# A change to a kernel

A Trainium2 kernel in raw Bass. Each change is traced through the code before it is run; then its result is given, and at the end why.

## The inputs

The reference program's inputs, by name, type and shape:

~~~text
dense_ctx: float32 [512, 16]
ids: int32 [512, 39]
tbl_0: float32 [1000, 16]
tbl_1: float32 [12500, 16]
tbl_2: float32 [1000, 16]
tbl_3: float32 [12500, 16]
tbl_4: float32 [12500, 16]
tbl_5: float32 [12500, 16]
tbl_6: float32 [125000, 16]
tbl_7: float32 [1250, 16]
tbl_8: float32 [125000, 16]
tbl_9: float32 [12500, 16]
tbl_10: float32 [1250, 16]
tbl_11: float32 [12500, 16]
tbl_12: float32 [125000, 16]
tbl_13: float32 [12500, 16]
tbl_14: float32 [1000, 16]
tbl_15: float32 [125000, 16]
tbl_16: float32 [125000, 16]
tbl_17: float32 [1000, 16]
tbl_18: float32 [1250, 16]
tbl_19: float32 [1250, 16]
tbl_20: float32 [125000, 16]
tbl_21: float32 [1000, 16]
tbl_22: float32 [125000, 16]
tbl_23: float32 [12500, 16]
tbl_24: float32 [125000, 16]
tbl_25: float32 [12500, 16]
tbl_26: float32 [1250, 16]
tbl_27: float32 [12500, 16]
tbl_28: float32 [12500, 16]
tbl_29: float32 [1000, 16]
tbl_30: float32 [1000, 16]
tbl_31: float32 [12500, 16]
tbl_32: float32 [125000, 16]
tbl_33: float32 [1000, 16]
tbl_34: float32 [1000, 16]
tbl_35: float32 [12500, 16]
tbl_36: float32 [1250, 16]
tbl_37: float32 [12500, 16]
tbl_38: float32 [125000, 16]
W_top1: float32 [272, 512]
b_top1: float32 [512]
W_top2: float32 [512, 256]
b_top2: float32 [256]
W_top3: float32 [256, 1]
L0_rec_W0: float32 [1521, 128]
L0_rec_W1: float32 [4992, 128]
~~~

## The kernel

This version passes the check below. Parts that the changes do not touch are left out, as marked.

~~~python
from contextlib import ExitStack
import concourse.bass as bass
from concourse import mybir
F32 = mybir.dt.float32
F32R = mybir.dt.float32r
BF16 = mybir.dt.bfloat16
F16 = mybir.dt.float16
I32 = mybir.dt.int32
ALU = mybir.AluOpType
ACT = mybir.ActivationFunctionType
P = 128
B, NF, D, O = 512, 39, 16, 128
CTX, H1, H2 = 16, 512, 256
TILE = 128
TILES = B // TILE
PAIRS = NF * (NF + 1) // 2
KT = -(-PAIRS // P)
REM = PAIRS - (KT - 1) * P
LEAP = 32
R = 3 * NF
COLS = 512
GROUPS = TILE * D // COLS
GB = COLS // D
BB = P // D
SUB = GB // BB
HALVES = 2
HB = BB // HALVES
HP = P // HALVES
MX = NF + 1
SELS = KT + 1
GS = TILES * GROUPS
M1, M2 = H1 // P, H2 // P
STEP = KT
BACK = STEP - 1
ROWS0 = 2 * NF
TURNED = R + BACK
EARLY = 32
CHUNKS = 4
NR = 9
NL = 2
NE = 2
CH = GS * CHUNKS
LOOK_P = 125
LOOK_T = 2
LOOK_S = 8
MID_S = 10
PARTS = 3
UNREAD = 8
def tiles_of(i):
    return (0,) if i == 0 else (2 * i - 1, 2 * i)
def right_index(c):
    return c // CHUNKS * (CHUNKS - 1) + max(c % CHUNKS - 1, 0)
def right_chunk(rc):
    return rc // (CHUNKS - 1) * CHUNKS + 1 + rc % (CHUNKS - 1)
def turns_first(q):
    return q % GROUPS == GROUPS - 1 and q < GS - 1
L2_SHARE = 6
def layer2_part(c):
    t, i = c // (GROUPS * CHUNKS) - 1, c % (GROUPS * CHUNKS) - (CHUNKS + 1)
    if t < 0 or t == TILES - 1 or i < 0:
        return None
    m0 = i * L2_SHARE
    return (t, m0, min(m0 + L2_SHARE, NF)) if m0 < NF else None
def mlp_tile(q):
    return q // GROUPS - 1 if q % GROUPS == GROUPS - 1 and q >= GROUPS else None
def turn_entries():
    tile = [[("tile", t, b) for b in range(4)] for t in range(TILES)]
    e = [[("e", q, 0)] for q in range(GS)]
    z = [[("z", q, j) for j in range(SUB)] for q in range(GS)]
    out = tile[0]
    for q in range(GS):
        out = out + (tile[q // GROUPS + 1] if turns_first(q) else []) + (z[q - 1] if q else []) + e[q]
    return out + z[GS - 1]
def field(m):
    return (m - BACK) % NF
def cin_tower(nc, A, out):
    ctx = ExitStack()
    with ctx:
        def sb(name, shape, dt=F32):
            return ctx.enter_context(nc.sbuf_tensor(name, shape, dt))
        def sem(name):
            return ctx.enter_context(nc.semaphore(name))
        def windows(ap, offset, *dims):
            return bass.AP(ap.tensor, ap.offset + offset, [ap.ap[0]] + [list(d) for d in dims])
# ... lines 85 to 87 left out
        looked = [look + mid, look]
        def in_banks(t):
            ends = [0, NL1, NL1 + NM][:len(looked) - t + 1]
            cuts = sorted(set(range(0, ends[-1], 4)) | set(ends))
            return [(n0 // 4, n0 % 4 * TILE, n0, n1) for n0, n1 in zip(cuts, cuts[1:])]
        def gathered(t, f0, f1):
            return sum(1 for f in range(f0, f1) if t >= LOOK_T or f not in looked[t])
        ident = sb("ident", [P, P])
# ... lines 96 to 105 left out
        wt1_ctx = sb("wt1_ctx", [CTX, H1])
        wt2 = sb("wt2", [P, M1, H2])
        wt3 = sb("wt3", [P, M2])
        b1 = sb("b1", [P, M1])
        b2 = sb("b2", [P, M2])
        ctx_t = sb("ctx_t", [CTX, B])
        ids = sb("ids", [P, TILES, NF], I32)
        emb = sb("emb", [P, NE, NF * D])
        ext = sb("ext", [P, D, TURNED])
        turned_room = [sb(f"turned{p}", [P, GROUPS, COLS]) for p in range(2)]
        turned = [there[0:TURNED, :, :] for there in turned_room]
        left = [sb(f"left{p}", [R, COLS]) for p in range(NL)]
        prod0 = [sb(f"prod0{p}", [ROWS0, COLS]) for p in range(2)]
        right_all = sb("right", [P, NR * 2, COLS])
        right = [right_all[:, 2 * p:2 * p + 2, :] for p in range(NR)]
        x1_sb = [sb(f"x1_sb{p}", [P, SUB, O]) for p in range(2)]
        diag = [sb(f"diag{p}", [P, SUB, HB, MX]) for p in range(2)]
        z_all = sb("z_sb", [P, 2, MX, TILE])
        z_sb = [z_all[:, p] for p in range(2)]
# ... lines 125 to 140 left out
        from_ctx = sb("from_ctx", [P, M1, B])
# ... lines 142 to 159 left out
        w0_parts = sb("w0_parts", [P, KT, 2, O], F32R)
        place_all = sb("place", [P, 3, STEP * R], F32R)
        place = [place_all[:, p, :] for p in range(3)]
        bank = [ctx.enter_context(nc.psum_tensor(f"bank{n}", [P, 512], F32)) for n in range(8)]
        ps_x = bank[0:2]
        ps_turn = bank[2:5]
        ps_mlp = bank[5]
        ps_left = bank[6:8]
        ps_place = [bank[n][0:R, :].rearrange("r (k h o) -> r k h o", k=2, o=O) for n in range(4)]
        ps_look_ids = bank[4:8]
        ps_look = bank[4:6]
        ps_mid = bank[6]
        ps_fields = bank[0]
        ps_ctx = bank[1]
        ps_last1 = [bank[n][:, 0:TILE] for n in (6, 7, 0, 1)]
        ps_last2 = bank[2:2 + M2]
        ps_last_y = bank[4]
        turn_order = turn_entries()
        def turn_bank(*entry):
            return ps_turn[turn_order.index(entry) % 3]
        def x_bank(q):
            return ps_x[q % 2]
        s_ids = sem("s_ids")
        s_look_tbl = sem("s_look_tbl")
# ... lines 184 to 197 left out
        s_look_ids_sb = sem("s_look_ids_sb")
        s_look_hot = sem("s_look_hot")
        s_look = sem("s_look")
        s_look_emb = sem("s_look_emb")
# ... lines 202 to 205 left out
        s_ctx_in = sem("s_ctx_in")
# ... lines 207 to 215 left out
        s_ones = sem("s_ones")
        s_gather_early = [sem(f"s_gather_early{t}") for t in range(TILES)]
        s_gather = [sem(f"s_gather{t}") for t in range(TILES)]
        s_ext = sem("s_ext")
        s_turn = sem("s_turn")
        s_turned_a = sem("s_turned_a")
        s_turned_d = sem("s_turned_d")
        s_left_in = [sem(f"s_left_in{p}") for p in range(NL)]
        s_right_in = [sem(f"s_right_in{p}") for p in range(NR)]
        s_left_ps = sem("s_left_ps")
        s_shift = sem("s_shift")
        s_left_first = sem("s_left_first")
        s_prod = sem("s_prod")
        s_l1 = sem("s_l1")
        s_x1 = sem("s_x1")
        s_m = sem("s_m")
        s_diag = sem("s_diag")
        s_z = sem("s_z")
        s_z_sb = sem("s_z_sb")
        s_r2 = sem("s_r2")
        s_r2_sb = sem("s_r2_sb")
        s_ctx = sem("s_ctx")
        s_from_ctx = sem("s_from_ctx")
# ... lines 239 to 244 left out
        s_y_sb = sem("s_y_sb")
# ... lines 246 to 248 left out
        def _(sp):
            sp.dma_start(ids[:, :, :], A["ids"].rearrange("(t p) f -> p t f", p=P)).then_inc(s_ids, 16)
            sp.dma_start(ident[:, :], A["ident"]).then_inc(s_ident, 16)
            sp.dma_start(sel[:, :, :], A["sel"][0:NF, :, :].bitcast(BF16)).then_inc(s_sel, 16)
            sp.dma_start(w0, A["w0"].rearrange("p k o -> p (k o)")).then_inc(s_w0, 16)
            sp.dma_start(w0_mirror, A["w0_mirror"].rearrange("p k o -> p (k o)")).then_inc(s_w0, 16)
            for n, f in enumerate(look):
                sp.dma_start(look_tbl[:, n, :, :], A[f"tbl_{f}"].rearrange("(p s) d -> p s d", s=LOOK_S)).then_inc(s_look_tbl, 16)
            for n, f in enumerate(mid):
                sp.dma_start(mid_tbl[:, n, :, :], A[f"tbl_{f}"].rearrange("(p s) d -> p s d", s=MID_S)).then_inc(s_mid_tbl, 16)
            sp.dma_start(wt1_ctx[:, :], A["wt1_ctx"]).then_inc(s_ctx_in, 16)
            sp.dma_start(ctx_t[:, :], A["ctx_t"]).then_inc(s_ctx_in, 16)
            sp.dma_start(b1[:, :], A["b1"]).then_inc(s_ctx_in, 16)
            sp.dma_start(w1[:, :, :], A["w1"]).then_inc(s_w1, 16)
            sp.dma_start(wt1[:, :, :], A["wt1"]).then_inc(s_wt, 16)
            sp.dma_start(wt2[:, :, :], A["wt2"]).then_inc(s_wt, 16)
            sp.dma_start(wt3[:, :], A["wt3"]).then_inc(s_wt, 16)
            sp.dma_start(b2[:, :], A["b2"]).then_inc(s_wt, 16)
            def load_left(q):
                t, g = divmod(q, GROUPS)
                if q > NL:
                    sp.wait_ge(s_left_ps, q - NL)
                for i in range(3):
                    sp.dma_start(left[q % NL][i * NF:(i + 1) * NF, :],
                                 turned[t % 2][BACK + STEP * i:BACK + STEP * i + NF, g, :],
                                 ).then_inc(s_left_in[q % NL], 16)
            def load_right(c):
                q, i = divmod(c, CHUNKS)
                t, g = divmod(q, GROUPS)
                rc = right_index(c)
                if rc >= NR:
                    sp.wait_ge(s_l1, right_chunk(rc - NR) + 1)
                for n, k in enumerate(tiles_of(i)):
                    sp.dma_start(right[rc % NR][0:R, n, :], turned[t % 2][k:k + R, g, :]).then_inc(s_right_in[rc % NR], 16)
            for q in range(GS):
                if q % GROUPS == 0:
                    sp.wait_ge(s_turned_a, 2 * (q // GROUPS + 1))
                    sp.wait_ge(s_turned_d, 2 * (q // GROUPS + 1))
                if q > 0:
                    load_left(q)
                for i in range(1, CHUNKS):
                    load_right(q * CHUNKS + i)
            sp.wait_ge(s_y_sb, TILES)
            sp.dma_start(out.rearrange("b o -> o b"), y_sb[:, :]).then_inc(s_out, 16)
            sp.wait_ge(s_out, 16)
        @block.gpsimd
        def _(pool):
            nc.gpsimd.iota(number_i[:, :], pattern=[[0, 1]], base=0, channel_multiplier=1).then_inc(s_look_first, 1)
            nc.gpsimd.iota(look_first[:, 0:1], pattern=[[0, 1]], base=0, channel_multiplier=LOOK_S).then_inc(s_look_first, 1)
            nc.gpsimd.iota(look_first[:, 1:2], pattern=[[0, 1]], base=0, channel_multiplier=MID_S).then_inc(s_look_first, 1)
            nc.gpsimd.iota(places_i, pattern=[[1, STEP * R]], base=0, channel_multiplier=0).then_inc(s_places, 1)
            pool.wait_ge(s_ids, 16)
            for t in range(TILES):
                if t >= NE:
                    pool.wait_ge(s_ext, 3 * (t - NE + 1))
                for f in range(NF):
                    if gathered(t, f, f + 1) == 0:
                        continue
                    nc.gpsimd.indirect_dma_start(
                        out=emb[:, t % NE, f * D:(f + 1) * D], out_offset=None, in_=A[f"tbl_{f}"],
                        in_offset=bass.IndirectOffsetOnAxis(ap=ids[:, t, f:f + 1], axis=0),
                    ).then_inc(s_gather_early[t] if f < EARLY else s_gather[t], 16)
        def take_turned(copy, t, b):
            return copy(turned[t % 2][:, :, :].rearrange("r g (j d b) -> r d (g j) b", d=D, b=HB)[:, b * 4:(b + 1) * 4, :, :],
                        turn_bank("tile", t, b)[0:TURNED, :].rearrange("r (d n b) -> r d n b", d=4, b=HB))
        @block.scalar
        def _(act):
            def extend(t, f0, f1):
                fields = emb[:, t % NE, :].rearrange("p (f d) -> p d f", d=D)
                thrice = ext[:, :, BACK:TURNED].rearrange("p d (i f) -> p i d f", i=3)
                nc.scalar.copy(thrice[:, :, :, f0:f1], fields[:, :, f0:f1].unsqueeze(1).to_broadcast([P, 3, D, f1 - f0]),
                               ).then_inc(s_ext, 1)
            def extend_early(t):
                if t:
                    act.wait_ge(s_turn, 4 * t)
                if t < LOOK_T:
                    act.wait_ge(s_look_emb, sum(len(looked[u]) for u in range(t + 1)))
                act.wait_ge(s_gather_early[t], 16 * gathered(t, 0, EARLY))
                extend(t, 0, EARLY)
            def extend_late(t):
                act.wait_ge(s_gather[t], 16 * gathered(t, EARLY, NF))
                extend(t, EARLY, NF)
                nc.scalar.copy(ext[:, :, 0:BACK], emb[:, t % NE, :].rearrange("p (f d) -> p d f", d=D)[:, :, NF - BACK:NF],
                               ).then_inc(s_ext, 1)
            def take_turned_a(t):
                for b in (0, 2):
                    act.wait_ge(s_turn, 4 * t + b + 1)
                    take_turned(nc.scalar.copy, t, b).then_inc(s_turned_a, 1)
            def take_left(q):
                act.wait_ge(s_left_in[q % NL], 48 * ((q + 1) // NL))
                if q >= 2:
                    act.wait_ge(s_prod, (q - 1) * CHUNKS)
                nc.scalar.copy(ps_left[q % 2][0:R, :], left[q % NL][0:R, :]).then_inc(s_left_ps, 1)
            def take_x1(q):
                act.wait_ge(s_l1, (q + 1) * CHUNKS)
                nc.scalar.copy(x1_sb[q % 2][:, :, :],
                               x_bank(q)[:, :].rearrange("p (j o) -> p j o", j=SUB)).then_inc(s_x1, 1)
            def take_z(q, j):
                act.wait_ge(s_z, q * SUB + j + 1)
                t, g = divmod(q, GROUPS)
                n, h = divmod(j, HALVES)
                b0 = g * GB + n * 2 * BB
                nc.scalar.copy(z_sb[t % 2][:, :, b0:b0 + 2 * BB].rearrange("n m (i h b) -> n h i b m", i=2, h=HALVES)[:, h],
                               turn_bank("z", q, j)[:, 0:BB * MX].rearrange("n (i b m) -> n i b m", i=2, m=MX)).then_inc(s_z_sb, 1)
            def take_r2(t):
                act.wait_ge(s_r2, t + 1)
                nc.scalar.copy(r2_sb[:, :], ps_mlp[:, 0:TILE]).then_inc(s_r2_sb, 1)
            def take_h1(t):
                act.wait_ge(s_h1_sum, t + 1)
                nc.scalar.activation(h1_sb[:, :, :], h1_sum[:, :, :], ACT.Relu).then_inc(s_h1_sb, 1)
            def take_h2(t):
                act.wait_ge(s_h2, t + 1)
                for m in range(M2):
                    last = nc.scalar.activation(h2_sb[:, m, :], ps_mlp[:, m * TILE:(m + 1) * TILE], ACT.Relu,
                                                bias=b2[:, m:m + 1])
                last.then_inc(s_h2_sb, 1)
            def take_y(t):
                act.wait_ge(s_y, t + 1)
                nc.scalar.copy(y_sb[:, t * TILE:(t + 1) * TILE], ps_mlp[0:1, 0:TILE]).then_inc(s_y_sb, 1)
# ... lines 368 to 386 left out
            act.wait_ge(s_mid_tbl, 16 * NM)
            nc.scalar.copy(mid_parts[:, :, :, 0, :], mid_tbl[:, :, :, :]).then_inc(s_mid_part, 1)
            act.wait_ge(s_mid_rest, 1)
            nc.scalar.copy(mid_parts[:, :, :, 1, :], mid_tbl[:, :, :, :]).then_inc(s_mid_part, 1)
            act.wait_ge(s_placed, KT)
            for n, ps in enumerate(ps_place):
                k0, k1 = 2 * n, min(2 * n + 2, KT)
                nc.scalar.copy(wr[:, k0:k1, :], ps[:, 0:k1 - k0, 0, :]).then_inc(s_wr_a, 1)
            extend_early(0)
            extend_late(0)
            take_turned_a(0)
            act.wait_ge(s_ctx_in, 16 * 3)
            act.wait_ge(s_wt, 16 * 4)
            for q in range(GS):
                for i in range(CHUNKS):
                    c = q * CHUNKS + i
                    before = layer2_part(c - 1) if c else None
                    if before and before[2] == NF:
                        take_r2(before[0])
                    if i == 0 and turns_first(q):
                        extend_late(q // GROUPS + 1)
                    if q > 0 and i == 0:
                        take_x1(q - 1)
                    if i == 0 and turns_first(q):
                        take_turned_a(q // GROUPS + 1)
                    if q > 0 and mlp_tile(q - 1) is not None and i == 0:
                        take_h2(mlp_tile(q - 1))
                    if q == 0:
                        act.wait_ge(s_ctx, i + 1)
                        nc.scalar.activation(from_ctx[:, i, :], ps_ctx[:, :], ACT.Identity,
                                             bias=b1[:, i:i + 1]).then_inc(s_from_ctx, 1)
                    if i == 1 and q < GS - 1:
                        take_left(q + 1)
                    if q > 0 and 1 <= i < 3:
                        take_z(q - 1, 2 * i - 2)
                        take_z(q - 1, 2 * i - 1)
                    if q > 0 and mlp_tile(q - 1) is not None and i == 2:
                        take_y(mlp_tile(q - 1))
                    if mlp_tile(q) is not None and i == 2:
                        take_h1(mlp_tile(q))
                    if i == CHUNKS - 1 and turns_first(q + 1):
                        extend_early((q + 1) // GROUPS + 1)
            take_x1(GS - 1)
            take_h2(TILES - 2)
            take_y(TILES - 2)
            for j in range(SUB):
                take_z(GS - 1, j)
            take_r2(TILES - 1)
            for m in range(M1):
                act.wait_ge(s_h1, TILES - 1 + m + 1)
                nc.scalar.activation(h1_sb[:, m, :], ps_last1[m], ACT.Relu, bias=b1[:, m:m + 1]).then_inc(s_h1_sb, 1)
            for m in range(M2):
                act.wait_ge(s_h2, TILES - 1 + m + 1)
                nc.scalar.activation(h2_sb[:, m, :], ps_last2[m][:, 0:TILE], ACT.Relu,
                                     bias=b2[:, m:m + 1]).then_inc(s_h2_sb, 1)
# ... lines 442 to 444 left out
        def _(dve):
            def take_turned_d(t):
                for b in (1, 3):
                    dve.wait_ge(s_turn, 4 * t + b + 1)
                    take_turned(nc.vector.tensor_copy, t, b).then_inc(s_turned_d, 1)
            def multiply(c):
                if c >= CH:
                    return
                q, i = divmod(c, CHUNKS)
                t, g = divmod(q, GROUPS)
                if i == 0:
                    if q:
                        dve.wait_ge(s_left_ps, q)
                    else:
                        dve.wait_ge(s_left_first, 1)
                    if q >= 2:
                        dve.wait_ge(s_l1, (q - 2) * CHUNKS + 1)
                    nc.vector.tensor_tensor(prod0[q % 2][:, :], turned[t % 2][0:ROWS0, g, :], ps_left[q % 2][0:ROWS0, :],
                                            ALU.mult).then_inc(s_prod, 1)
                    return
                rc = right_index(c)
                dve.wait_ge(s_right_in[rc % NR], 32 * (rc // NR + 1))
                nc.vector.tensor_tensor(right[rc % NR][0:R], right[rc % NR][0:R],
                                        ps_left[q % 2][0:R, :].unsqueeze(1).to_broadcast([R, 2, COLS]),
                                        ALU.mult).then_inc(s_prod, 1)
            def spread(q, j):
                if j == 0:
                    dve.wait_ge(s_m, q + 1)
                if q >= 2:
                    dve.wait_ge(s_z, (q - 2) * SUB + j // 2 * 2 + 2)
                e_m = turn_bank("e", q, 0)[:, j * NF:(j + 1) * NF].unsqueeze(1)
                nc.vector.tensor_tensor(diag[q % 2][:, j, :, 0:NF], e_m.to_broadcast([P, HB, NF]),
                                        own[:, :].unsqueeze(2).to_broadcast([P, HB, NF]),
                                        ALU.mult).then_inc(s_diag, 1)
            def add_ctx(t):
                dve.wait_ge(s_h1, t + 1)
                dve.wait_ge(s_from_ctx, M1)
                nc.vector.tensor_tensor(h1_sum[:, :, :], ps_mlp[:, :].rearrange("p (m b) -> p m b", m=M1),
                                        from_ctx[:, :, t * TILE:(t + 1) * TILE], ALU.add).then_inc(s_h1_sum, 1)
# ... lines 484 to 486 left out
                def step(last, n):
                    last.then_inc(s_where, 1)
                    dve.wait_ge(s_where, n)
# ... lines 490 to 510 left out
            def meet(k2):
                r = P if k2 < KT - 1 else REM
                if k2 >= 3:
                    dve.wait_ge(s_placed, k2 - 2)
                nc.vector.tensor_scalar(place[k2 % 3][0:r, :], places[0:r, :], where[11][0:r, k2:k2 + 1], None,
                                        ALU.is_equal).then_inc(s_place, 1)
            def compare(t, n):
                nc.vector.tensor_scalar(look_hot[:, n, :, :], look_ids[t][:, :, :], float(n), look_first_f[:, 0:1],
                                        ALU.subtract, ALU.is_equal).then_inc(s_look_hot, 1)
            def compare_mid(n):
                nc.vector.tensor_scalar(mid_hot[:, n, :, :], mid_ids[:, :, :], float(n), look_first_f[:, 1:2],
                                        ALU.subtract, ALU.is_equal).then_inc(s_mid_hot, 1)
            def add_parts(t, ps, fields):
                for n, f in enumerate(fields):
                    nc.vector.tensor_reduce(emb[:, t, f * D:(f + 1) * D],
                                            ps[:, n * PARTS * D:(n + 1) * PARTS * D].rearrange("b (a d) -> b d a", d=D),
                                            mybir.AxisListType.X, ALU.add).then_inc(s_look_emb, 1)
            def take_look(t):
                dve.wait_ge(s_look, t + 1)
                add_parts(t, ps_look[t], look)
# ... lines 531 to 585 left out
            add_parts(0, ps_mid, mid)
            for k2 in range(4, KT):
                meet(k2)
            dve.wait_ge(s_placed, KT)
            for n, ps in enumerate(ps_place):
                k0, k1 = 2 * n, min(2 * n + 2, KT)
                dve.wait_ge(s_wr_a, n + 1)
                nc.vector.tensor_tensor(wr[:, k0:k1, :], wr[:, k0:k1, :], ps[:, 0:k1 - k0, 1, :], ALU.add).then_inc(s_wr_d, 1)
            dve.wait_ge(s_look_ids_sb, len(in_banks(0)) + len(in_banks(1)))
            for n in range(LOOK_S):
                compare(1, n)
            take_turned_d(0)
            for c in range(3):
                multiply(c)
            for q in range(GS):
                for i in range(CHUNKS):
                    c = q * CHUNKS + i
                    if q > 0 and i == 0:
                        for j in range(SUB):
                            spread(q - 1, j)
                    if i == 0 and turns_first(q):
                        take_turned_d(q // GROUPS + 1)
                    if i == 2 and mlp_tile(q) is not None:
                        add_ctx(mlp_tile(q))
                    multiply(c + 3)
                    if q == 1 and i == 3:
                        take_look(1)
            for j in range(SUB):
                spread(GS - 1, j)
        @block.tensor
        def _(pe):
            def take_turn(*entry):
                e = turn_order.index(entry)
                if e >= 3:
                    kind, n, j = turn_order[e - 3]
                    if kind == "tile":
                        pe.wait_ge(s_turned_d if j % 2 else s_turned_a, 2 * n + j // 2 + 1)
                    elif kind == "e":
                        pe.wait_ge(s_diag, (n + 1) * SUB)
                    else:
                        pe.wait_ge(s_z_sb, n * SUB + j + 1)
                return turn_bank(*entry)
            def turn_tile(t):
                for b in range(4):
                    ps = take_turn("tile", t, b)
                    if b == 0:
                        pe.wait_ge(s_ext, 3 * (t + 1))
                    for d in range(4):
                        last = nc.tensor.transpose(ps[0:TURNED, d * TILE:(d + 1) * TILE], ext[:, b * 4 + d, :], ident[:, :])
                    last.then_inc(s_turn, 1)
            def layer1(c):
                q, i = divmod(c, CHUNKS)
                x = x_bank(q)
                r = R if i else ROWS0
                if i == 0 and q == 1:
                    pe.wait_ge(s_from_ctx, M1)
                if i == 0 and q >= 2:
                    pe.wait_ge(s_x1, q - 1)
                pe.wait_ge(s_prod, c + 1)
                for n, k in enumerate(tiles_of(i)):
                    prod = right[right_index(c) % NR][0:r, n, :] if i else prod0[q % 2][:, :]
                    for j in range(SUB):
                        last = nc.tensor.matmul(x[:, j * O:(j + 1) * O], prod[:, j * P:(j + 1) * P], wr[0:r, k, :],
                                                start=(k == 0 and j == 0), stop=(k == KT - 1 and j == SUB - 1))
                last.then_inc(s_l1, 1)
            def turn_e(q):
                t, g = divmod(q, GROUPS)
                ps = take_turn("e", q, 0)
                for j in range(SUB):
                    last = nc.tensor.transpose(ps[:, j * NF:(j + 1) * NF], turned[t % 2][0:NF, g, j * P:(j + 1) * P],
                                               ident[0:NF, 0:NF])
                last.then_inc(s_m, 1)
            def interact(q, n):
                if n == 0:
                    pe.wait_ge(s_x1, q + 1)
                z = [take_turn("z", q, 2 * n + h) for h in range(HALVES)]
                for i in range(2):
                    j = 2 * n + i
                    pe.wait_ge(s_diag, q * SUB + j + 1)
                    for h in range(HALVES):
                        rows = slice(h * HP, (h + 1) * HP)
                        last = nc.tensor.matmul(z[h][:, i * HB * MX:(i + 1) * HB * MX], x1_sb[q % 2][rows, j, :],
                                                diag[q % 2][rows, j, :, :].rearrange("p b m -> p (b m)"), start=True, stop=True)
                        if i == 1:
                            last.then_inc(s_z, 1)
            def layer2(t, m0, m1):
                if m0 == 0:
                    pe.wait_ge(s_z_sb, (t + 1) * (GROUPS * SUB))
                    if t:
                        pe.wait_ge(s_y_sb, t)
                for m in range(m0, m1):
                    last = nc.tensor.matmul(ps_mlp[:, 0:TILE], w1[:, field(m), :], z_sb[t % 2][:, m, :],
                                            start=(m == 0), stop=(m == NF - 1))
                if m1 == NF:
                    last.then_inc(s_r2, 1)
            def hidden1(t):
                pe.wait_ge(s_r2_sb, t + 1)
                for m in range(M1):
                    o, w = ps_mlp[:, m * TILE:(m + 1) * TILE], slice(m * P, (m + 1) * P)
                    nc.tensor.matmul(o, wt1[:, 0, w], z_sb[t % 2][:, NF, :], start=True, stop=False)
                    last = nc.tensor.matmul(o, wt1[:, 1, w], r2_sb[:, :], start=False, stop=True)
                last.then_inc(s_h1, 1)
            def hidden2(t):
                pe.wait_ge(s_h1_sb, t + 1)
                for m in range(M2):
                    for c in range(M1):
                        last = nc.tensor.matmul(ps_mlp[:, m * TILE:(m + 1) * TILE], wt2[:, c, m * P:(m + 1) * P],
                                                h1_sb[:, c, :], start=(c == 0), stop=(c == M1 - 1))
                last.then_inc(s_h2, 1)
            def output(t):
                pe.wait_ge(s_h2_sb, t + 1)
                for c in range(M2):
                    last = nc.tensor.matmul(ps_mlp[0:1, 0:TILE], wt3[:, c:c + 1], h2_sb[:, c, :],
                                            start=(c == 0), stop=(c == M2 - 1))
                last.then_inc(s_y, 1)
            def broadcast_ids(t):
                for n, f in enumerate(looked[t]):
                    nc.tensor.matmul(ps_look_ids[n // 4][0:LOOK_P, n % 4 * TILE:(n % 4 + 1) * TILE],
                                     ids_f[:, t, f:f + 1].to_broadcast([P, LOOK_P]), ident[:, :],
                                     start=True, stop=True).then_inc(s_look_ids, 1)
            def look_up(t):
                pe.wait_ge(s_look_part, 2)
                pe.wait_ge(s_look_rest, 2)
                for i in range(LOOK_S):
                    pe.wait_ge(s_look_hot, t * LOOK_S + i + 1)
                    for n in range(NL1):
                        last = nc.tensor.matmul(ps_look[t][:, n * PARTS * D:(n + 1) * PARTS * D], look_hot[:, i, n, :],
                                                look_parts[:, n, i, :, :].rearrange("p a d -> p (a d)"),
                                                start=(i == 0 and n == 0), stop=(i == LOOK_S - 1 and n == NL1 - 1))
                last.then_inc(s_look, 1)
            def look_up_mid():
                pe.wait_ge(s_mid_part, 2)
                pe.wait_ge(s_mid_rest, 2)
                pe.wait_ge(s_mid_hot, MID_S)
                for i in range(MID_S):
                    for n in range(NM):
                        last = nc.tensor.matmul(ps_mid[:, n * PARTS * D:(n + 1) * PARTS * D], mid_hot[:, i, n, :],
                                                mid_parts[:, n, i, :, :].rearrange("p a d -> p (a d)"),
                                                start=(i == 0 and n == 0), stop=(i == MID_S - 1 and n == NM - 1))
                last.then_inc(s_mid, 1)
            def place_weights(k2):
                r = P if k2 < KT - 1 else REM
                pe.wait_ge(s_place, k2 + 1)
                for k in range(KT):
                    last = nc.tensor.matmul(ps_place[k // 2][:, k % 2].rearrange("r h o -> r (h o)"),
                                            place[k2 % 3][0:r, k * R:(k + 1) * R],
                                            w0_parts[0:r, k2, :, :].rearrange("p h o -> p (h o)"),
                                            start=(k2 == 0 and k % 2 == 0),
                                            stop=(k2 == KT - 1 and (k % 2 == 1 or k == KT - 1)))
                last.then_inc(s_placed, 1)
# ... lines 736 to 751 left out
            look_up_mid()
            for k2 in range(2, KT):
                place_weights(k2)
            look_up(1)
            pe.wait_ge(s_wr_a, len(ps_place))
            pe.wait_ge(s_wr_d, len(ps_place))
            pe.wait_ge(s_ext, 1)
            for n in range(UNREAD):
                nc.tensor.matmul(ps_ctx[:, :], w0_parts[:, 0, 0, :], w0_parts[:, 0:2, :, :].rearrange("p k h o -> p (k h o)"),
                                 start=True, stop=True)
            pe.wait_ge(s_ident, 16)
            pe.wait_ge(s_ones, 2)
            turn_tile(0)
            pe.wait_ge(s_shift, 3)
            pe.wait_ge(s_turned_a, 2)
            pe.wait_ge(s_turned_d, 2)
            nc.tensor.matmul(ps_left[0][0:R, :], shift[:, :], turned[0][0:NF, 0, :], start=True, stop=True).then_inc(s_left_first, 1)
            pe.wait_ge(s_ctx_in, 16 * 3)
            pe.wait_ge(s_w1, 16)
            pe.wait_ge(s_wt, 16 * 4)
            for q in range(GS):
                for i in range(CHUNKS):
                    c = q * CHUNKS + i
                    layer1(c)
                    if i == 0 and turns_first(q):
                        turn_tile(q // GROUPS + 1)
                    if q == 0:
                        if i:
                            pe.wait_ge(s_from_ctx, i)
                        nc.tensor.matmul(ps_ctx[:, :], wt1_ctx[:, i * P:(i + 1) * P], ctx_t[:, :],
                                         start=True, stop=True).then_inc(s_ctx, 1)
                    if q > 0 and 1 <= i < 3:
                        interact(q - 1, i - 1)
                    if i == 3:
# ... lines 786 to 821 left out
_TABLES = [f"tbl_{f}" for f in range(NF)]
def _places():
    return ([[(row, k)] for k in range(KT - 1) for row in range(P)]
            + [[(row + LEAP * place, KT - 1) for place in range(3)] for row in range(REM)])
def _left(row):
    low = 3 * LEAP
    return row % LEAP if row < low else LEAP + (row - low) % (NF - LEAP)
_PAIRS = [(m, n) for n in range(NF) for m in range(n + 1)]
def _first_order():
    return {place: pair for pair, places in zip(_PAIRS, _places()) for place in places}
# ... lines 832 to 900 left out
def kernel(**inputs):
    import concourse.bacc as _bacc
    from concourse.bass_utils import run_bass_kernel_spmd as _run
    nc = _bacc.Bacc("TRN2", target_bir_lowering=False, num_devices=1)
    arrays, args = {}, {}
    for name, a in _laid_out(inputs).items():
        arrays[f"in_{name}"] = a
        args[name] = nc.dram_tensor(f"in_{name}", a.shape, mybir.dt.from_np(a.dtype), kind="ExternalInput").ap()
    y = nc.dram_tensor("out_y", (B, 1), F32, kind="ExternalOutput").ap()
    cin_tower(nc, args, y)
    return _run(nc, [arrays], core_ids=[0]).results[0]["out_y"]
~~~

## The check

Each version is built for the chip and then run in the instruction-level simulator with its race detector on. The run must end, and the outputs must be finite and agree with the reference within bounds. A version can fail by a data race, a semaphore race, a deadlock, NaN or inf, wrong values, a read of memory that it has not written, or a refusal by the build. The simulator fills memory that was never written with NaN and refuses most reads of bytes that still belong to an earlier tile.

## Change 1, to the kernel above

~~~diff
--- before.py
+++ after.py
@@ -34,7 +34,8 @@
 BACK = STEP - 1
 ROWS0 = 2 * NF
 TURNED = R + BACK
-EARLY = 32
+EARLY = NF - BACK
+EXT = 5
 CHUNKS = 4
 NR = 9
 NL = 2
@@ -45,7 +46,7 @@
 LOOK_S = 8
 MID_S = 10
 PARTS = 3
-UNREAD = 8
+UNREAD = 5
 def tiles_of(i):
     return (0,) if i == 0 else (2 * i - 1, 2 * i)
 def right_index(c):
@@ -54,6 +55,8 @@
     return rc // (CHUNKS - 1) * CHUNKS + 1 + rc % (CHUNKS - 1)
 def turns_first(q):
     return q % GROUPS == GROUPS - 1 and q < GS - 1
+def turn_chunk(q):
+    return 0 if q < GROUPS else 1
 L2_SHARE = 6
 def layer2_part(c):
     t, i = c // (GROUPS * CHUNKS) - 1, c % (GROUPS * CHUNKS) - (CHUNKS + 1)
@@ -170,13 +173,23 @@
         ps_look = bank[4:6]
         ps_mid = bank[6]
         ps_fields = bank[0]
-        ps_ctx = bank[1]
+        ps_ctx = [bank[7], bank[6], bank[1], bank[7]]
+        ps_unread = bank[0]
+        ps_right_first = [bank[4], bank[3]]
         ps_last1 = [bank[n][:, 0:TILE] for n in (6, 7, 0, 1)]
         ps_last2 = bank[2:2 + M2]
         ps_last_y = bank[4]
         turn_order = turn_entries()
         def turn_bank(*entry):
             return ps_turn[turn_order.index(entry) % 3]
+        def z_bank(q, j):
+            return ps_mlp if (q, j) == (GS - 1, SUB - 1) else turn_bank("z", q, j)
+        def z_copy(copy, q, j):
+            t, g = divmod(q, GROUPS)
+            n, h = divmod(j, HALVES)
+            b0 = g * GB + n * 2 * BB
+            return copy(z_sb[t % 2][:, :, b0:b0 + 2 * BB].rearrange("n m (i h b) -> n h i b m", i=2, h=HALVES)[:, h],
+                        z_bank(q, j)[:, 0:BB * MX].rearrange("n (i b m) -> n i b m", i=2, m=MX))
         def x_bank(q):
             return ps_x[q % 2]
         s_ids = sem("s_ids")
@@ -216,6 +229,7 @@
         s_ones = sem("s_ones")
         s_gather_early = [sem(f"s_gather_early{t}") for t in range(TILES)]
         s_gather = [sem(f"s_gather{t}") for t in range(TILES)]
+        s_gather_last = [sem(f"s_gather_last{t}") for t in range(TILES)]
         s_ext = sem("s_ext")
         s_turn = sem("s_turn")
         s_turned_a = sem("s_turned_a")
@@ -225,6 +239,8 @@
         s_left_ps = sem("s_left_ps")
         s_shift = sem("s_shift")
         s_left_first = sem("s_left_first")
+        s_right_first = sem("s_right_first")
+        s_left_first_sb = sem("s_left_first_sb")
         s_prod = sem("s_prod")
         s_l1 = sem("s_l1")
         s_x1 = sem("s_x1")
@@ -232,6 +248,7 @@
         s_diag = sem("s_diag")
         s_z = sem("s_z")
         s_z_sb = sem("s_z_sb")
+        s_z_last = sem("s_z_last")
         s_r2 = sem("s_r2")
         s_r2_sb = sem("s_r2_sb")
         s_ctx = sem("s_ctx")
@@ -266,6 +283,8 @@
             sp.dma_start(b2[:, :], A["b2"]).then_inc(s_wt, 16)
             def load_left(q):
                 t, g = divmod(q, GROUPS)
+                if q == NL:
+                    sp.wait_ge(s_prod, 2)
                 if q > NL:
                     sp.wait_ge(s_left_ps, q - NL)
                 for i in range(3):
@@ -287,7 +306,8 @@
                 if q > 0:
                     load_left(q)
                 for i in range(1, CHUNKS):
-                    load_right(q * CHUNKS + i)
+                    if (q, i) != (0, 1):
+                        load_right(q * CHUNKS + i)
             sp.wait_ge(s_y_sb, TILES)
             sp.dma_start(out.rearrange("b o -> o b"), y_sb[:, :]).then_inc(s_out, 16)
             sp.wait_ge(s_out, 16)
@@ -300,36 +320,37 @@
             pool.wait_ge(s_ids, 16)
             for t in range(TILES):
                 if t >= NE:
-                    pool.wait_ge(s_ext, 3 * (t - NE + 1))
+                    pool.wait_ge(s_ext, EXT * (t - NE + 1))
                 for f in range(NF):
                     if gathered(t, f, f + 1) == 0:
                         continue
                     nc.gpsimd.indirect_dma_start(
                         out=emb[:, t % NE, f * D:(f + 1) * D], out_offset=None, in_=A[f"tbl_{f}"],
                         in_offset=bass.IndirectOffsetOnAxis(ap=ids[:, t, f:f + 1], axis=0),
-                    ).then_inc(s_gather_early[t] if f < EARLY else s_gather[t], 16)
+                    ).then_inc(s_gather_early[t] if f < EARLY else s_gather[t] if f < NF - 1 else s_gather_last[t], 16)
         def take_turned(copy, t, b):
             return copy(turned[t % 2][:, :, :].rearrange("r g (j d b) -> r d (g j) b", d=D, b=HB)[:, b * 4:(b + 1) * 4, :, :],
                         turn_bank("tile", t, b)[0:TURNED, :].rearrange("r (d n b) -> r d n b", d=4, b=HB))
         @block.scalar
         def _(act):
-            def extend(t, f0, f1):
+            def extend_early(t, i):
+                if i == 0:
+                    if t:
+                        act.wait_ge(s_turn, 4 * t)
+                    if t < LOOK_T:
+                        act.wait_ge(s_look_emb, sum(len(looked[u]) for u in range(t + 1)))
+                    act.wait_ge(s_gather_early[t], 16 * gathered(t, 0, EARLY))
                 fields = emb[:, t % NE, :].rearrange("p (f d) -> p d f", d=D)
-                thrice = ext[:, :, BACK:TURNED].rearrange("p d (i f) -> p i d f", i=3)
-                nc.scalar.copy(thrice[:, :, :, f0:f1], fields[:, :, f0:f1].unsqueeze(1).to_broadcast([P, 3, D, f1 - f0]),
-                               ).then_inc(s_ext, 1)
-            def extend_early(t):
-                if t:
-                    act.wait_ge(s_turn, 4 * t)
-                if t < LOOK_T:
-                    act.wait_ge(s_look_emb, sum(len(looked[u]) for u in range(t + 1)))
-                act.wait_ge(s_gather_early[t], 16 * gathered(t, 0, EARLY))
-                extend(t, 0, EARLY)
-            def extend_late(t):
-                act.wait_ge(s_gather[t], 16 * gathered(t, EARLY, NF))
-                extend(t, EARLY, NF)
-                nc.scalar.copy(ext[:, :, 0:BACK], emb[:, t % NE, :].rearrange("p (f d) -> p d f", d=D)[:, :, NF - BACK:NF],
-                               ).then_inc(s_ext, 1)
+                nc.scalar.copy(ext[:, :, BACK + i * NF:BACK + i * NF + EARLY], fields[:, :, 0:EARLY]).then_inc(s_ext, 1)
+            def extend_late(t, f0, f1):
+                fields = emb[:, t % NE, :].rearrange("p (f d) -> p d f", d=D)
+                nc.scalar.copy(windows(ext[:, :, :], f0 - EARLY, (NF, 4), (TURNED, D), (1, f1 - f0)),
+                               fields[:, :, f0:f1].unsqueeze(1).to_broadcast([P, 4, D, f1 - f0])).then_inc(s_ext, 1)
+            def extend_rest(t):
+                act.wait_ge(s_gather[t], 16 * gathered(t, EARLY, NF - 1))
+                extend_late(t, EARLY, NF - 1)
+                act.wait_ge(s_gather_last[t], 16)
+                extend_late(t, NF - 1, NF)
             def take_turned_a(t):
                 for b in (0, 2):
                     act.wait_ge(s_turn, 4 * t + b + 1)
@@ -345,11 +366,11 @@
                                x_bank(q)[:, :].rearrange("p (j o) -> p j o", j=SUB)).then_inc(s_x1, 1)
             def take_z(q, j):
                 act.wait_ge(s_z, q * SUB + j + 1)
-                t, g = divmod(q, GROUPS)
-                n, h = divmod(j, HALVES)
-                b0 = g * GB + n * 2 * BB
-                nc.scalar.copy(z_sb[t % 2][:, :, b0:b0 + 2 * BB].rearrange("n m (i h b) -> n h i b m", i=2, h=HALVES)[:, h],
-                               turn_bank("z", q, j)[:, 0:BB * MX].rearrange("n (i b m) -> n i b m", i=2, m=MX)).then_inc(s_z_sb, 1)
+                z_copy(nc.scalar.copy, q, j).then_inc(s_z_sb, 1)
+            def take_ctx(m):
+                act.wait_ge(s_ctx, m + 1)
+                nc.scalar.activation(from_ctx[:, m, :], ps_ctx[m][:, :], ACT.Identity,
+                                     bias=b1[:, m:m + 1]).then_inc(s_from_ctx, 1)
             def take_r2(t):
                 act.wait_ge(s_r2, t + 1)
                 nc.scalar.copy(r2_sb[:, :], ps_mlp[:, 0:TILE]).then_inc(s_r2_sb, 1)
@@ -392,10 +413,17 @@
             for n, ps in enumerate(ps_place):
                 k0, k1 = 2 * n, min(2 * n + 2, KT)
                 nc.scalar.copy(wr[:, k0:k1, :], ps[:, 0:k1 - k0, 0, :]).then_inc(s_wr_a, 1)
-            extend_early(0)
-            extend_late(0)
+            act.wait_ge(s_ctx_in, 16 * 3)
+            take_ctx(0)
+            take_ctx(1)
+            for i in range(3):
+                extend_early(0, i)
+            extend_rest(0)
             take_turned_a(0)
-            act.wait_ge(s_ctx_in, 16 * 3)
+            act.wait_ge(s_left_first, 1)
+            nc.scalar.copy(left[0][0:R, :], ps_left[0][0:R, :]).then_inc(s_left_first_sb, 1)
+            take_ctx(2)
+            take_ctx(3)
             act.wait_ge(s_wt, 16 * 4)
             for q in range(GS):
                 for i in range(CHUNKS):
@@ -403,33 +431,35 @@
                     before = layer2_part(c - 1) if c else None
                     if before and before[2] == NF:
                         take_r2(before[0])
-                    if i == 0 and turns_first(q):
-                        extend_late(q // GROUPS + 1)
                     if q > 0 and i == 0:
                         take_x1(q - 1)
-                    if i == 0 and turns_first(q):
+                    if turns_first(q) and i == turn_chunk(q):
                         take_turned_a(q // GROUPS + 1)
                     if q > 0 and mlp_tile(q - 1) is not None and i == 0:
                         take_h2(mlp_tile(q - 1))
-                    if q == 0:
-                        act.wait_ge(s_ctx, i + 1)
-                        nc.scalar.activation(from_ctx[:, i, :], ps_ctx[:, :], ACT.Identity,
-                                             bias=b1[:, i:i + 1]).then_inc(s_from_ctx, 1)
-                    if i == 1 and q < GS - 1:
+                    if i == 1 and q < GS - 1 and not turns_first(q):
                         take_left(q + 1)
+                    if turns_first(q + 1) and q >= GROUPS and 1 <= i < 3:
+                        extend_early((q + 1) // GROUPS + 1, i - 1)
                     if q > 0 and 1 <= i < 3:
                         take_z(q - 1, 2 * i - 2)
                         take_z(q - 1, 2 * i - 1)
+                    if turns_first(q + 1) and q < GROUPS and i == 2:
+                        extend_early(1, 0)
+                        extend_early(1, 1)
+                    if i == turn_chunk(q) + 1 and turns_first(q):
+                        take_left(q + 1)
                     if q > 0 and mlp_tile(q - 1) is not None and i == 2:
                         take_y(mlp_tile(q - 1))
                     if mlp_tile(q) is not None and i == 2:
                         take_h1(mlp_tile(q))
                     if i == CHUNKS - 1 and turns_first(q + 1):
-                        extend_early((q + 1) // GROUPS + 1)
+                        extend_early((q + 1) // GROUPS + 1, 2)
+                        extend_rest((q + 1) // GROUPS + 1)
             take_x1(GS - 1)
             take_h2(TILES - 2)
             take_y(TILES - 2)
-            for j in range(SUB):
+            for j in (0, 2):
                 take_z(GS - 1, j)
             take_r2(TILES - 1)
             for m in range(M1):
@@ -456,14 +486,22 @@
                     if q:
                         dve.wait_ge(s_left_ps, q)
                     else:
-                        dve.wait_ge(s_left_first, 1)
+                        dve.wait_ge(s_left_first_sb, 1)
                     if q >= 2:
                         dve.wait_ge(s_l1, (q - 2) * CHUNKS + 1)
-                    nc.vector.tensor_tensor(prod0[q % 2][:, :], turned[t % 2][0:ROWS0, g, :], ps_left[q % 2][0:ROWS0, :],
+                    nc.vector.tensor_tensor(prod0[q % 2][:, :], turned[t % 2][0:ROWS0, g, :],
+                                            (ps_left[q % 2] if q else left[0])[0:ROWS0, :],
                                             ALU.mult).then_inc(s_prod, 1)
                     return
                 rc = right_index(c)
-                dve.wait_ge(s_right_in[rc % NR], 32 * (rc // NR + 1))
+                if rc == 0:
+                    for n in range(2):
+                        dve.wait_ge(s_right_first, n + 1)
+                        last = nc.vector.tensor_tensor(right[0][0:R, n, :], ps_right_first[n][0:R, :], left[0][0:R, :],
+                                                       ALU.mult)
+                    last.then_inc(s_prod, 1)
+                    return
+                dve.wait_ge(s_right_in[rc % NR], 32 * (rc // NR + (1 if rc % NR else 0)))
                 nc.vector.tensor_tensor(right[rc % NR][0:R], right[rc % NR][0:R],
                                         ps_left[q % 2][0:R, :].unsqueeze(1).to_broadcast([R, 2, COLS]),
                                         ALU.mult).then_inc(s_prod, 1)
@@ -586,13 +624,15 @@
             add_parts(0, ps_mid, mid)
             for k2 in range(4, KT):
                 meet(k2)
+            dve.wait_ge(s_look_ids_sb, len(in_banks(0)) + len(in_banks(1)))
+            for n in range(LOOK_S // 2):
+                compare(1, n)
             dve.wait_ge(s_placed, KT)
             for n, ps in enumerate(ps_place):
                 k0, k1 = 2 * n, min(2 * n + 2, KT)
                 dve.wait_ge(s_wr_a, n + 1)
                 nc.vector.tensor_tensor(wr[:, k0:k1, :], wr[:, k0:k1, :], ps[:, 0:k1 - k0, 1, :], ALU.add).then_inc(s_wr_d, 1)
-            dve.wait_ge(s_look_ids_sb, len(in_banks(0)) + len(in_banks(1)))
-            for n in range(LOOK_S):
+            for n in range(LOOK_S // 2, LOOK_S):
                 compare(1, n)
             take_turned_d(0)
             for c in range(3):
@@ -603,20 +643,28 @@
                     if q > 0 and i == 0:
                         for j in range(SUB):
                             spread(q - 1, j)
-                    if i == 0 and turns_first(q):
+                    if turns_first(q) and i == turn_chunk(q):
                         take_turned_d(q // GROUPS + 1)
                     if i == 2 and mlp_tile(q) is not None:
                         add_ctx(mlp_tile(q))
-                    multiply(c + 3)
+                    if turns_first(q) and turn_chunk(q) == 1 and i in (1, 2):
+                        if i == 2:
+                            multiply(c + 2)
+                            multiply(c + 3)
+                    else:
+                        multiply(c + 3)
                     if q == 1 and i == 3:
                         take_look(1)
             for j in range(SUB):
                 spread(GS - 1, j)
+            for j in (1, 3):
+                dve.wait_ge(s_z, (GS - 1) * SUB + j + 1)
+                z_copy(nc.vector.tensor_copy, GS - 1, j).then_inc(s_z_last, 1)
         @block.tensor
         def _(pe):
             def take_turn(*entry):
                 e = turn_order.index(entry)
-                if e >= 3:
+                if e >= 3 and entry != ("z", GS - 1, SUB - 1):
                     kind, n, j = turn_order[e - 3]
                     if kind == "tile":
                         pe.wait_ge(s_turned_d if j % 2 else s_turned_a, 2 * n + j // 2 + 1)
@@ -624,12 +672,12 @@
                         pe.wait_ge(s_diag, (n + 1) * SUB)
                     else:
                         pe.wait_ge(s_z_sb, n * SUB + j + 1)
-                return turn_bank(*entry)
+                return z_bank(*entry[1:]) if entry[0] == "z" else turn_bank(*entry)
             def turn_tile(t):
                 for b in range(4):
                     ps = take_turn("tile", t, b)
                     if b == 0:
-                        pe.wait_ge(s_ext, 3 * (t + 1))
+                        pe.wait_ge(s_ext, EXT * (t + 1))
                     for d in range(4):
                         last = nc.tensor.transpose(ps[0:TURNED, d * TILE:(d + 1) * TILE], ext[:, b * 4 + d, :], ident[:, :])
                     last.then_inc(s_turn, 1)
@@ -659,6 +707,8 @@
                 if n == 0:
                     pe.wait_ge(s_x1, q + 1)
                 z = [take_turn("z", q, 2 * n + h) for h in range(HALVES)]
+                if (q, n) == (GS - 1, 1):
+                    pe.wait_ge(s_y_sb, TILES - 1)
                 for i in range(2):
                     j = 2 * n + i
                     pe.wait_ge(s_diag, q * SUB + j + 1)
@@ -670,7 +720,11 @@
                             last.then_inc(s_z, 1)
             def layer2(t, m0, m1):
                 if m0 == 0:
-                    pe.wait_ge(s_z_sb, (t + 1) * (GROUPS * SUB))
+                    if t < TILES - 1:
+                        pe.wait_ge(s_z_sb, (t + 1) * (GROUPS * SUB))
+                    else:
+                        pe.wait_ge(s_z_sb, TILES * GROUPS * SUB - 2)
+                        pe.wait_ge(s_z_last, 2)
                     if t:
                         pe.wait_ge(s_y_sb, t)
                 for m in range(m0, m1):
@@ -723,6 +777,9 @@
                                                 mid_parts[:, n, i, :, :].rearrange("p a d -> p (a d)"),
                                                 start=(i == 0 and n == 0), stop=(i == MID_S - 1 and n == NM - 1))
                 last.then_inc(s_mid, 1)
+            def part_of_ctx(m):
+                nc.tensor.matmul(ps_ctx[m][:, :], wt1_ctx[:, m * P:(m + 1) * P], ctx_t[:, :],
+                                 start=True, stop=True).then_inc(s_ctx, 1)
             def place_weights(k2):
                 r = P if k2 < KT - 1 else REM
                 pe.wait_ge(s_place, k2 + 1)
@@ -752,12 +809,19 @@
             look_up_mid()
             for k2 in range(2, KT):
                 place_weights(k2)
-            look_up(1)
+            pe.wait_ge(s_ctx_in, 16 * 3)
+            part_of_ctx(0)
+            pe.wait_ge(s_look_emb, len(looked[0]))
+            part_of_ctx(1)
             pe.wait_ge(s_wr_a, len(ps_place))
             pe.wait_ge(s_wr_d, len(ps_place))
+            part_of_ctx(2)
+            look_up(1)
+            pe.wait_ge(s_from_ctx, 2)
+            part_of_ctx(3)
             pe.wait_ge(s_ext, 1)
             for n in range(UNREAD):
-                nc.tensor.matmul(ps_ctx[:, :], w0_parts[:, 0, 0, :], w0_parts[:, 0:2, :, :].rearrange("p k h o -> p (k h o)"),
+                nc.tensor.matmul(ps_unread[:, :], w0_parts[:, 0, 0, :], w0_parts[:, 0:2, :, :].rearrange("p k h o -> p (k h o)"),
                                  start=True, stop=True)
             pe.wait_ge(s_ident, 16)
             pe.wait_ge(s_ones, 2)
@@ -766,20 +830,17 @@
             pe.wait_ge(s_turned_a, 2)
             pe.wait_ge(s_turned_d, 2)
             nc.tensor.matmul(ps_left[0][0:R, :], shift[:, :], turned[0][0:NF, 0, :], start=True, stop=True).then_inc(s_left_first, 1)
-            pe.wait_ge(s_ctx_in, 16 * 3)
+            for n, k in enumerate(tiles_of(1)):
+                nc.tensor.matmul(ps_right_first[n][0:R, :], ident[0:TURNED, k:k + R], turned[0][0:TURNED, 0, :],
+                                 start=True, stop=True).then_inc(s_right_first, 1)
             pe.wait_ge(s_w1, 16)
             pe.wait_ge(s_wt, 16 * 4)
             for q in range(GS):
                 for i in range(CHUNKS):
                     c = q * CHUNKS + i
                     layer1(c)
-                    if i == 0 and turns_first(q):
+                    if turns_first(q) and i == turn_chunk(q):
                         turn_tile(q // GROUPS + 1)
-                    if q == 0:
-                        if i:
-                            pe.wait_ge(s_from_ctx, i)
-                        nc.tensor.matmul(ps_ctx[:, :], wt1_ctx[:, i * P:(i + 1) * P], ctx_t[:, :],
-                                         start=True, stop=True).then_inc(s_ctx, 1)
                     if q > 0 and 1 <= i < 3:
                         interact(q - 1, i - 1)
                     if i == 3:
~~~

### Trace

**Step 1: inventory, in diff order.**
- Constants: `EARLY` 32→33, `EXT = 5`, `UNREAD` 8→5, `turn_chunk`.
- PSUM: `ps_ctx` becomes banks 7, 6, 1, 7; `ps_unread` bank 0; `ps_right_first` banks 4 and 3; `z_bank` puts z(15,3) in bank 5.
- Semaphores: `s_gather_last`, `s_right_first`, `s_left_first_sb`, `s_z_last`.
- SP: `load_left(2)` waits `s_prod` 2; `load_right(1)` is dropped.
- Pool: waits by `EXT`; field 38 gets its own semaphore.
- ACT: `ext` written by three early and two late copies; `take_ctx` before the loop; copy of `ps_left[0]` to `left[0]`; `take_left` and `take_turned_a` moved; z(15,1), z(15,3) dropped.
- DVE: chunks 0 and 1 use new operands; `compare(1, …)` split; multiplies around q=7, 11 moved; two z copies.
- PE: context matmuls early, right-hand matmuls, tile turns at chunk 1 for q=7, 11, new final waits.

**Step 2: does `ext` get every column?** D=16, BACK=6, TURNED=123. Early copies write columns 6–38, 45–77 and 84–116 with fields 0–32. The late window has offset 0, step 39, count 4, width 5: columns 0–4, 39–43, 78–82, 117–121 with fields 33–37. The last one adds 5, 44, 83, 122 with field 38. The maximum is 122, inside 123, and `field(m) = (m - BACK) % NF` gives column 0 field 33. Patterns are partition plus three dims. Five increments per tile equal `EXT`; PE waits 5(t+1), Pool waits 5 then 10. Closed.

**Step 3: can a gather wait starve?** `s_gather[t]` counts `gathered(t, 33, 38)`, but `act.wait_ge(s_gather_last[t], 16)` is unconditional. Were field 38 in `look` or `mid`, Pool would skip it for tile 0 and ACT would hang. Those lists are in left-out lines 85–87, so this stays a residual risk. For tiles 2 and 3 every field is gathered.

**Step 4: `ext` and `emb` reuse.** Tile 1: q=2, i=2 runs `extend_early(1,0)` and (1,1), i=3 the rest. The look-up wait is met by `take_look(1)` at DVE q=1, i=3. Tile 2: q=6, i=1, 2, 3; `s_turn >= 8` comes from `turn_tile(1)` at q=3. Tile 3 likewise at q=10. No cycle.

**Step 5: context banks.** Bank 7, m=0: earlier ids there? Each look-up output needs NL1·48 ≤ 512, so NL1 ≤ 10 and tile 1's ids stop in bank 6; ids in bank 7 belong to tile 0's mid fields. PE has passed `pe.wait_ge(s_mid_hot, MID_S)` in `look_up_mid`, and those compares read copied `mid_ids`; the copy itself is in a left-out line. Bank 6, m=1: `s_look_emb >= len(looked[0])` closes DVE's reads of `ps_mid`. Bank 1, m=2: `s_wr_a`, `s_wr_d` at 4 close the `ps_place` reads. Bank 7 again, m=3: `s_from_ctx >= 2` closes the first read. `ps_left[0]` in bank 6 is written after the same wait. `take_left(1)` writes bank 7 on ACT after `take_ctx(3)`. Layer 1 of q=1 writes bank 1 after `s_from_ctx >= 4`. The unread matmuls in bank 0 follow the wr waits, and layer 1 restarts that bank with `start`.

**Step 6: does the new start order cycle?** ACT: wr copies, ctx 0, ctx 1, extends. PE: ctx 0, wait emb, ctx 1, wait wr, ctx 2, `look_up(1)`, wait from_ctx 2, ctx 3. DVE: parts, meets, compares 0–3, wr adds, compares 4–7. The early compares overwrite `look_hot`, read by `look_up(0)`. All printed ACT and DVE code from there on has no ids copy, so `s_look_ids_sb` must be fed by earlier, left-out code. The look-up of tile 0 is also before `look_up_mid` on PE, whose result DVE needs for `add_parts(0, ps_mid, mid)`. No cycle appears.

**Step 7: chunks 0 and 1 of q=0.** `ident[0:123, k:k+117]`, k=1, 2, against `turned[0][0:123, 0, :]` gives rows k…k+116, the rows the dropped DMA carried. Columns end at 119 of 128. K=123, M=117, N=512 fits one bank. Banks 4 and 3 were read as tile entries 2 and 1; `s_turned_a`/`s_turned_d >= 2` close that. DVE reads one PSUM and one SBUF tensor, which the Trainium skill's PSUM page allows (at most one tensor input from PSUM). The next writer of bank 3 is e(0), turn index 4. Its place after `if i == 3` is left out, but the entry follows `layer1(3)` there, which waits `s_prod` 4. Bank 4 is next written by z(0,0) during q=1. `left[0]` comes from ACT before `s_left_first_sb`, and chunks 2, 3 read `ps_left[0]` behind the same wait.

**Step 8: slot counts.** `left[0]` readers end at `s_prod` 2, which `load_left(2)` waits for; `take_left(2)` waits 48·(3//2)=48, the first three DMAs on that semaphore. Ring 0 of `right`: rc=9 waits 32·1, rc=18 waits 64, matching one fewer load. rc=1: 32, rc=10: 64. The load of rc=9 waits `s_l1 >= 2`.

**Step 9: q=7 by hand.** DVE i=0: spread(6), multiply 31. i=1: `take_turned_d(2)`, no multiply. i=2: `add_ctx(0)`, multiply 32, 33. i=3: 34. None skipped. PE layer 1 of 28–31 needs products up to 31, ready from i=0, so hidden1 within q=7 can feed `add_ctx`. PE turn entries stay tile, z, e: tile b0 waits z(5,2), b2 waits `s_diag` 28, b3 waits b0's ACT copy. z(6,2) waits tile b3, copied by DVE at i=1. ACT i=2 takes z(6,2), z(6,3), then `take_left(8)`, then h1; SP's load has `s_turned` 6 and `s_left_ps` 6. Chunk 32 waits `s_left_ps` 8. No cycle. At q=3, chunk 0 keeps the old turn, and `take_left(4)` follows z(2,1).

**Step 10: old `turned` rows.** Tile 2 overwrites `turned[0]` at q=7; tile 0's readers ended by q=3, and the new PE reads precede e(0). Closed.

**Step 11: the tail.** z(15,2) waits e(15) by `s_diag` 64. z(15,3) in bank 5 waits `s_y_sb >= 3`. Could output(2) sit after interact(15,1) on PE, left out? The former order needed ACT's z(15,0), issued after `take_y(2)`, before z(15,3); so output(2) already comes first. ACT takes j=0, 2 (`s_z` 61, 63), DVE j=1, 3 (62, 64). `s_z_sb` ends at 62, `s_z_last` at 2, as layer2(3) waits; this also protects bank 5 before the overwrite. The halves written to `z_sb[1]` are disjoint, and DVE's copy has three free dims. Tile 1's layer 2 and `hidden1(1)`, which read that buffer earlier, precede `s_z` 62 on PE.

**Step 12: weighing.** No printed line yields a fault. The riskiest new access is z(15,3) in bank 5, closed by `pe.wait_ge(s_y_sb, TILES - 1)` and `pe.wait_ge(s_z_last, 2)`. What remains is the unconditional wait for field 38 and the unseen setup lines. The forecast is a pass.

Verdict before the run: it passes the check (chance of passing: 83 in 100).

### Result

The version failed with a data race.

~~~text
RaceCondition: Single-core race (core 0)
WRITE(bank7) without proper synchronization with prior op READ(bank7) which is Activation instruction #36, but this WRITE is only synchronized with Activation instructions through #33.
Prior Instruction I-753 : ACT Activation wait:S[s_ctx]>=4 out=[dt.float32@from_ctx_set+1536:[[2048, 128], [1, 512]]] in=[dt.float32@bank7_set:[[512, 128], [1, 512]], dt.float32@b1_set+3:[[4, 128], [1, 1]], 1, 0] func=ActivationFunctionType.Identity  update:S[s_from_ctx]++1
Current Instruction I-756 : ACT TensorCopy wait:S[s_left_in1]>=48 out=[dt.float32@bank7_set:[[512, 117], [1, 512]]] in=[dt.float32@left1_set:[[512, 117], [1, 512]]]  update:S[s_left_ps]++1
~~~

## Why change 1 failed

Another version passed the same check. Against the failing version:

~~~diff
--- before.py
+++ after.py
@@ -357,6 +357,8 @@
                     take_turned(nc.scalar.copy, t, b).then_inc(s_turned_a, 1)
             def take_left(q):
                 act.wait_ge(s_left_in[q % NL], 48 * ((q + 1) // NL))
+                if q == 1:
+                    act.wait_ge(s_from_ctx, M1)
                 if q >= 2:
                     act.wait_ge(s_prod, (q - 1) * CHUNKS)
                 nc.scalar.copy(ps_left[q % 2][0:R, :], left[q % NL][0:R, :]).then_inc(s_left_ps, 1)
~~~

`ps_ctx = [bank[7], bank[6], bank[1], bank[7]]` makes `take_ctx(3)` read bank 7 (I-753). The next ACT instruction touching that bank is `take_left(1)`, which writes `ps_left[1]`, also bank 7 (I-756). Both are on ACT, but program order does not count as completion for the checker.

`take_left(1)` waits only for `s_left_in1 >= 48`. Those DMAs follow SP's `sp.wait_ge(s_turned_a, 2 * (q // GROUPS + 1))`, so that chain proves ACT only up to the second copy of `take_turned_a(0)`. After it come the copy into `left[0]`, `take_ctx(2)` and `take_ctx(3)`: three instructions, matching "through #33" against #36. The `s_prod` wait starts at q = 2.

In the passing kernel `ps_ctx = bank[1]`, so no context read touched bank 7; bank 1's next writer, `layer1`, waited for `s_from_ctx`.

The repair's `act.wait_ge(s_from_ctx, M1)` at q == 1 waits for the completion increment of the fourth read, a real ordering and so a cure. The rule comes from the message.

Whether a chip would be harmed is unclear: the Trainium skill calls ScalarE's queue strict FIFO and says back-to-back ACTIVATEs overlap by about 93 ns, but does not say whether a later write can overtake an earlier read there (not run).

The trace in hindsight. Step 5 went wrong. It named the exact pair and closed it with "`take_left(1)` writes bank 7 on ACT after `take_ctx(3)`". That is issue order on one queue, taken as completion without a wait to carry it. The other reads that the step names were closed by semaphores before their bank was rewritten; this one had none.

The printed code showed the gap. In `take_left` at q = 1 the only active wait is `act.wait_ge(s_left_in[q % NL], 48 * ((q + 1) // NL))`. Its producer, `load_left(1)`, skips both of its conditional waits and inherits only `s_turned_a` and `s_turned_d` from SP. The counts of 2 that SP waits for are both reached without `take_ctx(3)`, whose own signal is `s_from_ctx`.

Step 8 checked the count 48 for `take_left(2)` only, and did not ask what the same count at `take_left(1)` proves about ACT. Step 12 then ranked bank 5 as the riskiest access and passed over bank 7. The other recounted numbers hold.

To carry over. When a change moves a PSUM result into a bank that the same engine later writes, look for a wait that covers the completion of the earlier read, tracing a DMA semaphore back to the last instruction it proves; queue order did not satisfy the checker here.
